# A change to a kernel

A Trainium2 kernel in raw Bass. Each change is traced through the code before it is run; then its result is given, and at the end why.

## The inputs

From the reference program:

~~~python
kernel_name = 'mk_cond_seq_d2_seqx_r4_787b85'
~~~

The reference program's inputs, by name, type and shape:

~~~text
x: float32 [2, 1024, 288]
cond_1152: float32 [2, 288]
L0_cond_W_qkv: float32 [288, 864]
L0_cond_b_qkv: float32 [864]
L0_cond_W_proj: float32 [288, 288]
L0_cond_b_proj: float32 [288]
L0_cond_W_fc1: float32 [288, 1152]
L0_cond_b_fc1: float32 [1152]
L0_cond_W_fc2: float32 [1152, 288]
L0_cond_b_fc2: float32 [288]
L0_cond_W_ada: float32 [288, 1728]
L0_cond_b_ada: float32 [1728]
L1_cond_w_adaln: float32 [288, 1728]
L1_cond_b_adaln: float32 [1728]
L1_cond_w_qkv: float32 [288, 864]
L1_cond_b_qkv: float32 [864]
L1_cond_w_proj: float32 [288, 288]
L1_cond_b_proj: float32 [288]
L1_cond_w_gate: float32 [288, 4]
L1_cond_w1: float32 [4, 288, 1152]
L1_cond_b1: float32 [4, 1152]
L1_cond_w2: float32 [4, 1152, 288]
L1_cond_b2: float32 [4, 288]
~~~

## The kernel

This version passes the check below. Parts that the changes do not touch are left out, as marked.

~~~python
from contextlib import ExitStack
import concourse.bass as bass
from concourse import mybir
ACT = mybir.ActivationFunctionType
ALU = mybir.AluOpType
AX_X = mybir.AxisListType.X
F32 = mybir.dt.float32
F32R = mybir.dt.float32r
BF16 = mybir.dt.bfloat16
ds = bass.ds
P = 128
B, SEQ, C, H = 2, 1024, 288, 16
D = C // H
FF = 4 * C
E = 4
TOKENS = B * SEQ
TILES = TOKENS // P
FULL = C // P
REST = C - FULL * P
KC = FULL + 1
NF = FF // P
BLK = 512
TPB = BLK // P
NBLK = TOKENS // BLK
HALVES = SEQ // BLK
EPS = 1e-6
SCALE = float(D) ** -0.5
HG = 4
GPB = H // HG
GROUPS = B * GPB
KT = SEQ // P
PARTS = ((0, 0), (1, 0), (0, 1))
STACK = len(PARTS) * REST
W_LO = slice(REST, 2 * REST)
H_LO = slice(2 * REST, STACK)
HI, LO, STK = 0, FULL, 2 * FULL
SLOT = 2 * FULL + 1
PASSES = [(k + FULL * wp, k + FULL * hp, P) for k in range(FULL) for wp, hp in PARTS] + [(STK, STK, STACK)]
CX = C + STACK - REST
CHUNK = [(0, P), (P, P), (2 * P, STACK)]
Q_TERMS, K_TERMS = (0, 0, 0, 1, 1, 2), (0, 1, 2, 0, 1, 0)
ROWS = len(Q_TERMS) * D
QK_HEADS = 2 * H
CHUNK_HEADS = P // D
QK_CHUNKS = -(-QK_HEADS // CHUNK_HEADS)
def chunk_rows(c):
    return min(CHUNK_HEADS, QK_HEADS - CHUNK_HEADS * c) * D
def chunk_pieces(c):
    heads = range(CHUNK_HEADS * c, min(CHUNK_HEADS * (c + 1), QK_HEADS))
    out = []
    for n in sorted({h // HG for h in heads}):
        own = [h for h in heads if h // HG == n]
        out.append(((own[0] - heads[0]) * D, len(own) * D, n // GPB, n % GPB, own[0] % HG * D))
    return out
def load_chunks(eng, dst, src, sem):
    for k in range(FULL):
        eng.dma_start(dst(k)[:], src[k * P:(k + 1) * P]).then_inc(sem, 16)
    for n in range(len(PARTS)):
        eng.dma_start(dst(FULL)[n * REST:(n + 1) * REST], src[FULL * P:C]).then_inc(sem, 16)
CHUNK_LOADS = FULL + len(PARTS)
def row(ap, n):
    return ap.rearrange("(o c) -> o c", o=1).broadcast_to([n, ap.shape[0]])
def scopes(nc, ctx, stage):
    def sb(name, shape, dt):
        return ctx.enter_context(nc.sbuf_tensor(f"{stage}_{name}", shape, dt))
    def banks(name, n, width=1):
        shape = [P, 512] if width == 1 else [P, width, 512]
        return [ctx.enter_context(nc.psum_tensor(f"{stage}_{name}{i}", shape, F32)) for i in range(n)]
    sems = []
    @ctx.callback
    def _():
        nc.clear_and_free_semaphores(sems)
        nc.all_engine_barrier()
    def sem(name):
        sems.append(nc.alloc_semaphore(name=f"{stage}_{name}"))
        return sems[-1]
    return sb, banks, sem
CK = C // 3
def modulation(nc, T, x, cond, layers):
    with ExitStack() as ctx:
        sb, banks, sem = scopes(nc, ctx, "ada")
# ... lines 82 to 92 left out
        ps = banks("ada", NA)
        psT = banks("adaT", 1)[0]
        psG = banks("gateP", 2)
# ... lines 96 to 112 left out
        def _(sp):
# ... lines 114 to 117 left out
            for l in range(2):
                sp.dma_start(w[l][:], layers[l].w_ada.rearrange("(k p) n -> p k n", p=CK)).then_inc(w_in[l], 16)
                sp.dma_start(brow[l][:], row(layers[l].b_ada, B)).then_inc(small_in, 16)
                for n, part in enumerate((2, 5)):
                    sp.dma_start(bgate[l][:, n, :], row(layers[l].b_ada[part * C:(part + 1) * C], P)
# ... lines 123 to 126 left out
        def _(pool):
# ... lines 128 to 132 left out
        def _(act):
# ... lines 134 to 136 left out
        def _(dve):
# ... lines 138 to 145 left out
            for l in range(2):
# ... lines 147 to 151 left out
                for n, part in enumerate((0, 1, 3, 4)):
                    c0 = part * C
                    nc.vector.tensor_scalar(acols[l][:, n, 0:FULL * P], arow[l][:, c0:c0 + FULL * P],
                                            float(n % 2), None, ALU.add)
                    tail = arow[l][:, c0 + FULL * P:c0 + C].rearrange("p (o c) -> p o c", o=1)
                    last = nc.vector.tensor_scalar(acols[l][:, n, FULL * P:CX].rearrange("p (o c) -> p o c", c=REST),
# ... lines 158 to 160 left out
                for j, (_, r) in enumerate(CHUNK):
# ... lines 162 to 171 left out
        def _(pe):
# ... lines 173 to 175 left out
            for l in range(2):
# ... lines 177 to 184 left out
                if l:
                    pe.wait_ge(cols_out, 1)
                pe.wait_ge(acols_ready, l + 1)
                for n in range(4):
                    for j, (c0, r) in enumerate(CHUNK):
                        at = (j * 4 + n) * B
                        last = nc.tensor.transpose(psT[0:r, at:at + B], acols[l][:, n, c0:c0 + r], T.ident[0:B, 0:B])
                last.then_inc(cols_ready, 1)
                for g, part in enumerate((2, 5)):
                    for b in range(B):
                        n = 4 * l + 2 * g + b
                        if n >= 2:
                            pe.wait_ge(gate_out, n - 1)
                        for j in range(KC):
                            last = nc.tensor.matmul(psG[n % 2][:, 0:C], screp[:, j, b, :],
                                                    w[l][:, j, part * C:(part + 1) * C],
                                                    start=(j == 0), stop=(j == KC - 1))
                        last.then_inc(gate_ready, 1)
def wait_alone(eng, sem, value, passed):
    eng.wait_ge(sem, value)
    eng.sem_inc(passed, 1)
class Norm:
    def __init__(self, sb, sem):
        self.stats = sb("bn_stats", [P, TPB, 6], F32)
        self.mv = sb("mean_var", [P, TPB, 2], F32)
        self.veps = sb("var_eps", [P, TPB], F32)
        self.std = sb("std", [P, TPB], F32)
        self.rstd = sb("rstd", [P, TPB], F32)
        self.xn = sb("x_normed", [P, TPB, CX], F32)
        self.h = sb("h_mod", [P, KC, BLK], F32)
        self.steps = sem("norm_steps")
        self.passed = sem("waits_passed")
        self.var_ready = sem("var_ready")
        self.std_ready = sem("std_ready")
        self.xn_ready = sem("xn_ready")
        self.xt_ready = sem("xt_ready")
        self.h_ready = sem("h_ready")
        self.hi_ready = sem("hi_ready")
        self.parts_ready = sem("parts_ready")
def norm_variance(nc, dve, N, X, i):
    for t in range(TPB):
        last = nc.vector.bn_stats(N.stats[:, t, :], X[:, ds(i * TPB + t, 1), :].rearrange("p o c -> p (o c)"))
    last.then_inc(N.steps, 1)
    wait_alone(dve, N.steps, i * 3 + 1, N.passed)
    for t in range(TPB):
        last = nc.vector.bn_aggr(N.mv[:, t, :], N.stats[:, t, :])
    last.then_inc(N.steps, 1)
    dve.wait_ge(N.steps, i * 3 + 2)
    nc.vector.tensor_scalar(N.veps[:], N.mv[:, :, 1], EPS, None, ALU.add).then_inc(N.var_ready, 1)
def norm_tiles(nc, dve, N, X, i):
    dve.wait_ge(N.std_ready, i + 1)
    nc.vector.reciprocal(N.rstd[:], N.std[:]).then_inc(N.steps, 1)
    dve.wait_ge(N.steps, i * 3 + 3)
    dve.wait_ge(N.xt_ready, (i + 1) * KC)
    for t in range(TPB):
        x = X[:, ds(i * TPB + t, 1), :]
        again = x[:, :, FULL * P:C].broadcast_to([P, len(PARTS) - 1, REST])
        nc.vector.tensor_scalar(N.xn[:, t, 0:C], x.rearrange("p o c -> p (o c)"),
                                N.mv[:, t, 0:1], N.rstd[:, t:t + 1], ALU.subtract, ALU.mult)
        last = nc.vector.tensor_scalar(N.xn[:, t, C:CX].rearrange("p (o c) -> p o c", c=REST), again,
                                       N.mv[:, t, 0:1], N.rstd[:, t:t + 1], ALU.subtract, ALU.mult)
    last.then_inc(N.xn_ready, 1)
def norm_transposes(nc, pe, N, T, psT, i):
    pe.wait_ge(N.xn_ready, i + 1)
    for j, (c0, r) in enumerate(CHUNK):
        pe.wait_ge(N.h_ready, i * KC + j + 1)
        for t in range(TPB):
            last = nc.tensor.transpose(psT[j][0:r, t * P:(t + 1) * P], N.xn[:, t, c0:c0 + r], T.ident[:])
        last.then_inc(N.xt_ready, 1)
def norm_root(nc, act, N, i):
    act.wait_ge(N.var_ready, i + 1)
    nc.scalar.activation(N.std[:], N.veps[:], ACT.Sqrt).then_inc(N.std_ready, 1)
def norm_modulate(nc, act, N, mod, which, psT, b, i):
    for j, (_, r) in enumerate(CHUNK):
        act.wait_ge(N.xt_ready, (i + 1) * KC + j + 1)
# ... lines 260 to 272 stand in the diff
        hi, lo, part = (HI + j, LO + j, slice(0, P)) if j < FULL else (STK, STK, W_LO)
        nc.vector.tensor_copy(w[0:r, hi, :], f32[0:r, j, :]).then_inc(whi, 1)
        eng.wait_ge(whi, j + 1)
        nc.vector.tensor_tensor(w[part, lo, :], f32[part, j, :], w[part, hi, :].bitcast(F32), ALU.subtract
                                ).then_inc(w_ready, 1)
def over_blocks(eng, body):
    with eng.Fori(0, NBLK - 1) as i:
        body(i, True)
    body(NBLK - 1, False)
def entry(i):
    return slice(i // HALVES, i // HALVES + 1) if isinstance(i, int) else ds(i // HALVES, 1)
def qkv_stage(nc, T, l, W):
    with ExitStack() as ctx:
        sb, banks, sem = scopes(nc, ctx, f"qkv{l}")
        wst = sb("wqkv_f32", [P, KC, 3 * C], F32)
        w = sb("wqkv_parts", [P, SLOT, 3 * C], F32R)
        bqk = sb("b_qk", [CHUNK_HEADS * D, QK_CHUNKS], F32)
        bv = sb("b_v", [P, C], F32)
        N = Norm(sb, sem)
        hT = sb("hT_parts", [P, SLOT, BLK], F32R)
        thirds = [sb(f"thirds{c}", [CHUNK_HEADS * D, 3, BLK], BF16) for c in range(QK_CHUNKS)]
        rest = [sb(f"rest{c}", [CHUNK_HEADS * D, BLK], F32) for c in range(QK_CHUNKS)]
        psT = banks("xT", KC)
        psQ = banks("qk", 2)
        psV = banks("v", 2)
        w_in = sem("w_in")
        b_in = sem("b_in")
        whi_ready = sem("whi_ready")
        w_ready = sem("w_ready")
        v_filled = sem("v_filled")
        qk_ready = sem("qk_ready")
        v_ready = sem("v_ready")
        v_out = sem("v_out")
        first_ready = sem("first_ready")
        rest_ready = sem("rest_ready")
        second_ready = sem("second_ready")
        thirds_ready = sem("thirds_ready")
        stored = [sem(f"stored{c}") for c in range(QK_CHUNKS)]
        pieces = [len(chunk_pieces(c)) for c in range(QK_CHUNKS)]
        block = ctx.enter_context(nc.Block())
        @block.sync
        def _(sp):
            load_chunks(sp, lambda k: wst[:, k, :], W.w_qkv, w_in)
            for c in range(QK_CHUNKS):
                r = chunk_rows(c)
                c0 = c * CHUNK_HEADS * D
                sp.dma_start(bqk[0:r, c:c + 1], W.b_qkv[c0:c0 + r].rearrange("(p o) -> p o", o=1)).then_inc(b_in, 16)
            sp.dma_start(bv[:], row(W.b_qkv[2 * C:3 * C], P)).then_inc(b_in, 16)
            with sp.Fori(0, B) as b:
# ... lines 322 to 328 stand in the diff
                                         ).then_inc(stored[c], 16)
            for c in range(QK_CHUNKS):
                sp.wait_ge(stored[c], 16 * pieces[c] * (NBLK + 1))
        @block.gpsimd
        def _(pool):
            v = T.V[:].rearrange("p g k (j d) -> p (g k j) d", j=HG)
            nc.gpsimd.memset(v[:, :, D:D + 1], 1.0).then_inc(v_filled, 1)
            nc.gpsimd.memset(v[:, :, D + 1:32], 0.0).then_inc(v_filled, 1)
# ... lines 337 to 350 stand in the diff
                    act.wait_ge(rest_ready, i * QK_CHUNKS + c + 1)
                    nc.scalar.activation(thirds[c][0:r, 1, :], rest[c][0:r, :], ACT.Identity
                                         ).then_inc(second_ready, 1)
                for c in range(QK_CHUNKS):
                    r = chunk_rows(c)
                    act.wait_ge(qk_ready, i * QK_CHUNKS + c + 1)
                    act.wait_ge(stored[c], (i + 1) * (16 * pieces[c]))
                    nc.scalar.activation(thirds[c][0:r, 0, :], psQ[c % 2][0:r, :], ACT.Identity,
                                         bias=bqk[0:r, c:c + 1]).then_inc(first_ready, 1)
                    if c:
                        second(c - 1)
                    if c == 1 and more:
                        norm_root(nc, act, N, i + 1)
# ... lines 364 to 369 stand in the diff
            dve.sem_inc(v_out, 2)
            dve.sem_inc(N.parts_ready, KC)
            norm_variance(nc, dve, N, T.X, 0)
            dve.wait_ge(w_in, 16 * CHUNK_LOADS)
            split_weight(nc, dve, w, wst, whi_ready, w_ready)
# ... lines 375 to 400 stand in the diff
                    dst = T.V[:, ds(b * GPB, GPB), ds(half * TPB + t, 1), :].rearrange(
                        "p g o (j d) -> p (g o) j d", j=HG)[:, :, :, 0:D]
                    nc.vector.tensor_tensor(dst, psV[t % 2][:, 0:C].rearrange("p (g j d) -> p g j d", g=GPB, j=HG),
                                            bv[:].rearrange("p (g j d) -> p g j d", g=GPB, j=HG),
                                            ALU.add).then_inc(v_out, 1)
            over_blocks(dve, body)
        @block.tensor
        def _(pe):
            pe.sem_inc(N.xt_ready, KC)
            norm_transposes(nc, pe, N, T, psT, 0)
            pe.wait_ge(w_ready, KC)
            def body(i, more):
                for c in range(QK_CHUNKS):
                    r = chunk_rows(c)
                    c0 = c * CHUNK_HEADS * D
                    if c >= 2:
                        pe.wait_ge(rest_ready, i * QK_CHUNKS + c - 1)
                    for n, (ws, hs, rows) in enumerate(PASSES):
                        if c == 0 and n % len(PARTS) == 0:
                            pe.wait_ge(N.parts_ready, (i + 1) * KC + n // len(PARTS) + 1)
                        last = nc.tensor.matmul(psQ[c % 2][0:r, :], w[0:rows, ws, c0:c0 + r], hT[0:rows, hs, :],
                                                start=(n == 0), stop=(n == len(PASSES) - 1))
                    last.then_inc(qk_ready, 1)
                if more:
                    norm_transposes(nc, pe, N, T, psT, i + 1)
                for t in range(TPB):
                    pe.wait_ge(v_out, i * TPB + t + 1)
                    for n, (ws, hs, rows) in enumerate(PASSES):
                        last = nc.tensor.matmul(psV[t % 2][:, 0:C], hT[0:rows, hs, t * P:(t + 1) * P],
                                                w[0:rows, ws, 2 * C:3 * C], start=(n == 0), stop=(n == len(PASSES) - 1))
                    last.then_inc(v_ready, 1)
                pe.wait_ge(rest_ready, i * QK_CHUNKS + QK_CHUNKS)
            over_blocks(pe, body)
SLOTS = 3
assert HG * HALVES * KT % SLOTS == 1
STEPS = HALVES * KT
ITEMS = HG * KT * 2
PER_STEP = [5, 5, 5, 4, 5, 4, 5, 4, 5, 4, 5, 4, 5, 4, 0, 0]
COPY_STEP, RECIP_STEP, SPREAD_STEP, DIVIDE_STEP = KT + 1, KT + 3, KT + 5, KT + 6
MAX_FIRST = [sum(PER_STEP[:s]) for s in range(STEPS)]
UNIT = 2
TURN_STEP = STEPS - 2
def attention_stage(nc, T, l, W):
    with ExitStack() as ctx:
        sb, banks, sem = scopes(nc, ctx, f"att{l}")
        QS = [sb(f"QS{s}", [P, HG, SEQ], BF16) for s in range(SLOTS)]
        KS = [sb(f"KS{s}", [P, HG, SEQ], BF16) for s in range(SLOTS)]
        VG = [sb(f"VG{s}", [P, KT, HG * 32], F32) for s in range(SLOTS)]
        PR = [sb(f"probs{s}", [P, HG, BLK], F32) for s in range(2)]
        mx = sb("mx", [P, HG * KT, 2], F32)
        negm = sb("neg_max", [P, HG * KT], F32)
        mrow = sb("neg_max_rows", [HG * KT, 2, P], BF16)
        OZ = [sb(f"OZ{s}", [P, BLK], F32) for s in range(HALVES)]
        sums = [sb(f"sums{s}", [P, HG * BLK // P], F32) for s in range(HALVES)]
        inv = [sb(f"inverse{s}", [P, HG * BLK // P], F32) for s in range(HALVES)]
        RR = [sb(f"inverse_rows{s}", [P, BLK], F32) for s in range(HALVES)]
        psS = banks("scores", SLOTS)
        psM = banks("for_max", SLOTS)
        psO = banks("out", HALVES)
        ones_in = sem("ones_in")
        loaded = [sem(f"loaded{s}") for s in range(SLOTS)]
        m_loaded = [sem(f"m_loaded{s}") for s in range(SLOTS)]
        scores_ready = sem("scores_ready")
        exp_done = sem("exp_done")
        pv_done = sem("pv_done")
        row_ready = sem("row_ready")
        row_read = sem("row_read")
        negm_ready = sem("negm_ready")
        mT_ready = sem("mT_ready")
        mhi_ready = sem("mhi_ready")
        mrow_ready = sem("mrow_ready")
        oz_ready = sem("oz_ready")
        rows_zero = sem("rows_zero")
        sums_in = [sem(f"sums_in{s}") for s in range(HALVES)]
        inv_ready = [sem(f"inv_ready{s}") for s in range(HALVES)]
# ... lines 476 to 480 left out
        def over_groups(eng, body):
            body(0, 0, 0)
            with eng.Fori(0, (GROUPS - 2) // SLOTS) as it:
# ... lines 484 to 498 left out
        def _(sp):
            def load(g, s):
                for n, (q, k) in enumerate(zip(Q_TERMS, K_TERMS)):
                    for dst, which, term in ((QS[s], 0, q), (KS[s], 1, k)):
                        src = T.qk_scr[g:g + 1, which, term] if isinstance(g, int) else T.qk_scr[ds(g, 1), which, term]
                        sp.dma_start(dst[n * D:(n + 1) * D, :, :], src.rearrange("o (j d) n -> d (o j) n", j=HG)
                                     ).then_inc(loaded[s], 16)
                src = T.V[:, g] if isinstance(g, int) else T.V[:, ds(g, 1)].rearrange("p o k n -> p (o k) n")
# ... lines 507 to 514 left out
            def turn_sums(g, half):
                rows = slice(D, P, 32)
                sp.wait_ge(oz_ready, g * 2 + half + 1)
                sp.dma_start(sums[half][:], OZ[half][rows, :]).then_inc(sums_in[half], 16)
# ... lines 519 to 521 left out
                sp.dma_start(RR[half][rows, :], inv[half][:]).then_inc(inv_in[half], 16)
# ... lines 523 to 525 left out
            for j in range(HG):
                for g in range(GPB):
                    h = g * HG + j
                    sp.dma_start(T.wp[32 * j:32 * j + D, g, :], W.w_proj[h * D:(h + 1) * D, :]).then_inc(wp_in, 16)
            sp.dma_start(T.wp[D:D + 1, 0, :], row(W.b_proj, 1)).then_inc(wp_in, 16)
# ... lines 531 to 545 left out
        def _(pool):
# ... lines 547 to 549 left out
        def _(act):
            act.sem_inc(exp_done, UNIT * SLOTS)
            def finish(g, half):
                act.wait_ge(pv_done, g * STEPS + (half + 1) * KT + 2)
                act.wait_ge(o_ready, g * 2 + half + 1)
                nc.scalar.activation(OZ[half][:], psO[half][:], ACT.Copy).then_inc(oz_ready, 1)
# ... lines 556 to 569 left out
        def _(dve):
            dve.sem_inc(row_read, SLOTS)
            dve.sem_inc(mrow_ready, 1)
            dve.sem_inc(o_ready, 2)
# ... lines 574 to 580 left out
            def rows_out(g, s, before):
# ... lines 582 to 586 left out
                nc.vector.tensor_tensor(mrow[:, 1, :], max_bank(s, ITEMS)[0:HG * KT, 0:P], mrow[:, 0, :], ALU.subtract
# ... lines 588 to 591 left out
            def divide(g, half):
                dve.wait_ge(z_ready, g * 2 + half + 1)
                dst = T.O[:, g] if isinstance(g, int) else T.O[:, ds(g, 1)].rearrange("p o n -> p (o n)")
                nc.vector.tensor_tensor(dst[:, half * BLK:(half + 1) * BLK], OZ[half][:], psO[half][:], ALU.mult
# ... lines 596 to 600 left out
            def body(g, s, use):
                ns = next_of(s, use)[0]
                for st in range(STEPS):
# ... lines 604 to 610 left out
                    for at, what in ((RECIP_STEP, recip), (DIVIDE_STEP, divide)):
                        if st == at - KT and not is_first(g):
                            what(g - 1, 1)
                        if st == at:
# ... lines 615 to 619 left out
        def _(pe):
            pe.sem_inc(pv_done, 2)
            def max_item(g, s, m):
                j, t, half = m // (2 * KT), m // 2 % KT, m % 2
                pe.wait_ge(row_read, g * ITEMS + m + 1)
                nc.tensor.matmul(max_bank(s, m)[:], QS[s][0:ROWS, j, t * P:(t + 1) * P],
                                 KS[s][0:ROWS, j, half * BLK:(half + 1) * BLK], start=True, stop=True
# ... lines 627 to 630 left out
            def scores(g, s, st, j):
                half, k = divmod(st, KT)
                pe.wait_ge(exp_done, g * (UNIT * HG * STEPS) + UNIT * (HG * st + j + 1))
                nc.tensor.matmul(score_bank(s, st, j)[:], KS[s][0:ROWS + 2, j, k * P:(k + 1) * P],
                                 QS[s][0:ROWS + 2, j, half * BLK:(half + 1) * BLK], start=True, stop=True
# ... lines 636 to 651 left out
            pe.wait_ge(loaded[0], LOADS)
            for m in range(ITEMS):
                max_item(0, 0, m)
            turn(0, 0)
            def body(g, s, use):
                ns, nuse = next_of(s, use)
                pe.wait_ge(m_loaded[s], 32 * (use + 1))
                if not is_last(g):
                    pe.wait_ge(loaded[ns], LOADS * (nuse + 1))
                    pe.wait_ge(mrow_ready, g + 2)
                for st in range(STEPS):
                    items = [] if is_last(g) else list(range(MAX_FIRST[st], MAX_FIRST[st] + PER_STEP[st]))
                    last = (g, s, st - 1) if st else None if is_first(g) else (g - 1, (s - 1) % SLOTS, STEPS - 1)
                    fronts = [[lambda: scores(g, s, st, 0), lambda: scores(g, s, st, 1)],
                              [lambda: scores(g, s, st, 2)], [lambda: last and weigh(*last, range(0, 2))],
                              [lambda: scores(g, s, st, 3), lambda: last and weigh(*last, range(2, HG))]]
                    for n, front in enumerate(fronts):
                        for one in front:
                            one()
                        for m in items[n:n + 1]:
                            max_item(g + 1, ns, m)
                    if st == TURN_STEP and not is_last(g):
                        turn(g + 1, ns)
                    for m in items[len(fronts):]:
                        max_item(g + 1, ns, m)
                    if st == SPREAD_STEP - KT and not is_first(g):
                        spread(g - 1, 1)
                    if st == SPREAD_STEP:
                        spread(g, 0)
            over_groups(pe, body)
            weigh(GROUPS - 1, (GROUPS - 1) % SLOTS, STEPS - 1)
            spread(GROUPS - 1, 1)
class Staging:
    def __init__(self, sb, sem):
        self.w1, self.w2 = sb("w1_f32", [P, FF], F32), sb("w2_f32", [P, NF // KC, C], F32)
        self.w1_in, self.w2_in = sem("w1_in"), sem("w2_in")
        self.w1_split, self.w2_split = sem("w1_split"), sem("w2_split")
        self.hi_ready = sem("w_hi_ready")
def load_expert(sp, S, W, e, n):
    w2 = W.w2[e].rearrange("(f p) n -> p f n", p=P)
    for k in range(KC):
        if n * KC + k:
            sp.wait_ge(S.w1_split, n * KC + k + 1)
        if k < FULL:
            sp.dma_start(S.w1[:], W.w1[e, k * P:(k + 1) * P]).then_inc(S.w1_in, 16)
        else:
            for m in range(len(PARTS)):
                sp.dma_start(S.w1[m * REST:(m + 1) * REST], W.w1[e, FULL * P:C]).then_inc(S.w1_in, 16)
        if n * KC + k:
            sp.wait_ge(S.w2_split, n * KC + k + 1)
        sp.dma_start(S.w2[:], w2[:, 3 * k:3 * k + 3, :]).then_inc(S.w2_in, 16)
def load_biases(sp, W, e, b1, b2, sem):
    sp.dma_start(b1[:], W.b1[e].rearrange("(f p) -> p f", p=P), allow_slow_non_contiguous=True).then_inc(sem, 16)
    sp.dma_start(b2[:], row(W.b2[e], P)).then_inc(sem, 16)
def split_expert(nc, pool, S, w1, w2, n):
    for k, (_, r) in enumerate(CHUNK):
        hi, lo, part = (HI + k, LO + k, slice(0, P)) if k < FULL else (STK, STK, W_LO)
        pool.wait_ge(S.w1_in, 16 * (n * CHUNK_LOADS + (k + 1 if k < FULL else CHUNK_LOADS)))
        nc.gpsimd.tensor_copy(w1[0:r, hi, :], S.w1[0:r]).then_inc(S.hi_ready, 1)
        pool.wait_ge(S.hi_ready, n * 2 * KC + 2 * k + 1)
        nc.gpsimd.tensor_tensor(w1[part, lo, :], S.w1[part], w1[part, hi, :].bitcast(F32), ALU.subtract
                                ).then_inc(S.w1_split, 1)
        if k == FULL:
            pool.wait_ge(S.w1_split, (n + 1) * KC + 1)
        f = slice(3 * k, 3 * k + 3)
        pool.wait_ge(S.w2_in, 16 * (n * KC + k + 1))
        nc.gpsimd.tensor_copy(w2[:, 0, f, :], S.w2[:]).then_inc(S.hi_ready, 1)
        pool.wait_ge(S.hi_ready, n * 2 * KC + 2 * k + 2)
        nc.gpsimd.tensor_tensor(w2[:, 1, f, :], S.w2[:], w2[:, 0, f, :].bitcast(F32), ALU.subtract
                                ).then_inc(S.w2_split, 1)
def project_stage(nc, T, l, W, moe):
    with ExitStack() as ctx:
        sb, banks, sem = scopes(nc, ctx, f"proj{l}")
        upd = sb("update", [P, TPB, C], F32)
# ... lines 726 to 734 stand in the diff
        bias_in = sem("bias_in")
        wg_in = sem("wg_in")
        wg_zero = sem("wg_zero")
        wghi_ready = sem("wghi_ready")
        wg_ready = sem("wg_ready")
        lg_ready = sem("lg_ready")
        lg_copied = sem("lg_copied")
        lgT_ready = sem("lgT_ready")
        lgT_read = sem("lgT_read")
        chain = sem("route_steps")
        ex_ready = sem("ex_ready")
        if moe:
            wgs = sb("w_gate_f32", [P, KC, P], F32)
            wg = sb("w_gate_parts", [P, SLOT, P], F32R)
            lg = sb("logits_sb", [E, BLK], F32)
            LG = sb("logits_all", [P, TILES, E], F32)
            rank = sb("rank", [P, TILES, E], F32)
            cmp = sb("cmp", [P, TILES], F32)
            top = sb("top", [P, TILES], F32)
            ex = sb("ex", [P, TILES, E], F32)
            den = sb("den", [P, TILES], F32)
        def over_inner_blocks(eng, body):
            body(0, False, True)
            with eng.Fori(1, NBLK - 1) as i:
                body(i, True, True)
            body(NBLK - 1, True, False)
        block = ctx.enter_context(nc.Block())
        @block.sync
        def _(sp):
            if moe:
                sp.wait_ge(wg_zero, 1)
                load_chunks(sp, lambda k: wgs[:, k, 0:E], W.w_gate, wg_in)
            load_expert(sp, S, W, 0, 0)
            load_biases(sp, W, 0, T.b1[0], T.b2[0], bias_in)
            sp.wait_ge(bias_in, 32)
        @block.gpsimd
        def _(pool):
            if moe:
                nc.gpsimd.memset(wgs[:], 0.0).then_inc(wg_zero, 1)
            pool.sem_inc(S.w1_split, 1)
            pool.sem_inc(S.w2_split, 1)
            split_expert(nc, pool, S, T.w1[0], T.w2[0], 0)
        @block.scalar
        def _(act):
            act.sem_inc(N.h_ready, KC)
            norm_root(nc, act, N, 0)
            def copy_logits(i):
                act.wait_ge(lg_ready, i + 1)
                nc.scalar.activation(lg[:], psL[0:E, :], ACT.Copy).then_inc(lg_copied, 1)
            def body(i, before, more):
                if more:
                    norm_root(nc, act, N, i + 1)
# ... lines 787 to 792 stand in the diff
                act.wait_ge(chain, 2)
                nc.scalar.activation(ex[:], ex[:], ACT.Exp).then_inc(ex_ready, 1)
        @block.vector
        def _(dve):
            dve.sem_inc(N.parts_ready, KC)
# ... lines 798 to 804 stand in the diff
                x = T.X[:, ds(i * TPB, TPB), :]
                nc.vector.tensor_tensor(x, x, upd[:], ALU.add).then_inc(added, 1)
                wait_alone(dve, added, i + 1, N.passed)
                norm_variance(nc, dve, N, T.X, i)
# ... lines 809 to 815 stand in the diff
                dve.wait_ge(wg_in, 16 * CHUNK_LOADS)
                split_weight(nc, dve, wg, wgs, wghi_ready, wg_ready)
# ... lines 818 to 824 stand in the diff
            if not moe:
                return
            copy_logits(NBLK - 1)
            dve.wait_ge(lgT_read, NBLK)
            n = 0
            def step(ins):
                nonlocal n
                n += 1
                ins.then_inc(chain, 1)
                dve.wait_ge(chain, n)
            step(nc.vector.tensor_reduce(top[:], LG[:], AX_X, ALU.max))
            step(nc.vector.tensor_tensor(ex[:], LG[:], top[:].rearrange("p (t o) -> p t o", o=1).broadcast_to([P, TILES, E]),
                                         ALU.subtract))
            step(nc.vector.memset(rank[:], 0.0))
            for a in range(E):
                for c in range(a + 1, E):
                    step(nc.vector.tensor_tensor(cmp[:], LG[:, :, a], LG[:, :, c], ALU.is_ge))
                    step(nc.vector.tensor_tensor(rank[:, :, c], rank[:, :, c], cmp[:], ALU.add))
                    step(nc.vector.scalar_tensor_tensor(out=rank[:, :, a], in0=rank[:, :, a], scalar=1.0, in1=cmp[:],
                                                        op0=ALU.add, op1=ALU.subtract))
            step(nc.vector.tensor_scalar(rank[:], rank[:], 2.0, None, ALU.is_lt))
            dve.wait_ge(ex_ready, 1)
            step(nc.vector.tensor_tensor(ex[:], ex[:], rank[:], ALU.mult))
            step(nc.vector.reduce_sum(den[:], ex[:], AX_X))
            step(nc.vector.reciprocal(den[:], den[:]))
            step(nc.vector.tensor_tensor(T.cw[:], ex[:], den[:].rearrange("p (t o) -> p t o", o=1).broadcast_to([P, TILES, E]),
                                         ALU.mult))
        @block.tensor
        def _(pe):
            pe.sem_inc(N.xt_ready, KC)
# ... lines 855 to 879 stand in the diff
            project(0)
            for i in range(NBLK):
                if i + 1 < NBLK:
                    project(i + 1)
                if moe and i:
                    logits(i - 1)
                norm_transposes(nc, pe, N, T, psT, i)
                if moe and i:
                    turn_logits(i - 1)
            if moe:
                logits(NBLK - 1)
                turn_logits(NBLK - 1)
def mlp_stage(nc, T, l, W, experts):
    with ExitStack() as ctx:
        sb, banks, sem = scopes(nc, ctx, f"mlp{l}")
        SETS = min(2, experts)
        RING = 3
        LAG = 2
        w1, w2, b1, b2 = T.w1, T.w2, T.b1, T.b2
        taken = 0
        def in_O(name, shape, dt):
            nonlocal taken
            n = shape[1] * (shape[2] if len(shape) == 3 else 1)
            ap = T.O[:].rearrange("p g n -> p (g n)")[:, taken:taken + n]
            taken += n
            return ap if len(shape) == 2 else ap.rearrange("p (a b) -> p a b", a=shape[1])
        if experts > 1:
            S = Staging(in_O, sem)
            w1 = [w1[0], sb("w1_parts1", [P, SLOT, FF], F32R)]
            w2 = [w2[0], sb("w2_parts1", [P, 2, NF, C], F32R)]
            b1 = [b1[0], sb("b1_1", [P, NF], F32)]
            b2 = [b2[0], sb("b2_1", [P, C], F32)]
        g32 = [in_O(f"gelu{n}", [P, BLK], F32) for n in range(RING)]
        upd = in_O("update", [P, TPB, C], F32)
        gb2 = in_O("gated_b2", [P, C], F32)
        hp = [sb(f"hidden_parts{n}", [P, 2, BLK], F32R) for n in range(RING)]
        psH = banks("hidden", RING)
        psY = banks("y", TPB)
        passed = sem("waits_passed")
        bias_in = [sem(f"bias_in{s}") for s in range(SETS)]
        bias_used = sem("bias_used")
        h_ready = sem("h_ready")
        gelu_ready = sem("gelu_ready")
        hi_ready = sem("hi_ready")
        parts_ready = sem("parts_ready")
        used = sem("hidden_used")
        y_read = sem("y_read")
        steps = sem("update_steps")
        def over_experts(eng, body):
            if experts == 1:
                body(0, 0, 0)
            else:
                with eng.Fori(0, experts // SETS) as it:
                    for s in range(SETS):
                        body(it * SETS + s, s, it)
        block = ctx.enter_context(nc.Block())
        @block.sync
        def _(sp):
            if experts > 1:
                sp.sem_inc(bias_in[0], 32)
            for e in range(1, experts):
                load_expert(sp, S, W, e, e - 1)
                if e >= SETS:
                    sp.wait_ge(bias_used, e - SETS + 1)
                load_biases(sp, W, e, b1[e % SETS], b2[e % SETS], bias_in[e % SETS])
        @block.gpsimd
        def _(pool):
            if experts > 1:
                pool.sem_inc(S.w1_split, 1)
                pool.sem_inc(S.w2_split, 1)
            for e in range(1, experts):
                if e >= SETS:
                    pool.wait_ge(used, (e - SETS + 1) * NBLK * NF + RING)
                split_expert(nc, pool, S, w1[e % SETS], w2[e % SETS], e - 1)
        @block.scalar
        def _(act):
            def body(e, s, use):
                if experts > 1:
                    act.wait_ge(bias_in[s], (use + 1) * 32)
                with act.Fori(0, NBLK) as i:
                    at = (e * NBLK + i) * NF
                    for f in range(NF):
                        act.wait_ge(h_ready, at + f + 1)
                        act.wait_ge(parts_ready, at + f + 1)
# ... lines 964 to 967 left out
        def _(dve):
            dve.sem_inc(parts_ready, RING)
            dve.sem_inc(y_read, TPB)
            def body(e, s, use):
                if experts > 1:
                    wait_alone(dve, bias_in[s], (use + 1) * 32, passed)
                with dve.Fori(0, NBLK) as i:
                    n = e * NBLK + i
                    gate = T.gate[l][:, 1, entry(i), :].rearrange("p o c -> p (o c)")
                    def weight(t):
                        return 1.0 if experts == 1 else \
                            T.cw[:, ds(i * TPB + t, 1), ds(e, 1)].rearrange("p t e -> p (t e)")
                    for f in range(NF):
                        dve.wait_ge(gelu_ready, n * NF + f + 1)
                        dve.wait_ge(used, n * NF + f + 1)
                        nc.vector.tensor_copy(hp[f % RING][:, 0, :], g32[f % RING][:]).then_inc(hi_ready, 1)
                        dve.wait_ge(hi_ready, n * NF + f + 1)
                        nc.vector.tensor_tensor(hp[f % RING][:, 1, :], g32[f % RING][:],
                                                hp[f % RING][:, 0, :].bitcast(F32), ALU.subtract
                                                ).then_inc(parts_ready, 1)
                        if f == NF // 2:
                            nc.vector.tensor_tensor(gb2[:], gate, b2[s][:], ALU.mult).then_inc(steps, 1)
                            dve.wait_ge(steps, n * 3 + 1)
                            for t in range(TPB):
                                x = T.X[:, ds(i * TPB + t, 1), :].rearrange("p o c -> p (o c)")
# ... lines 993 to 996 left out
                    for t in range(TPB):
                        nc.vector.scalar_tensor_tensor(out=upd[:, t, :], in0=psY[t][:, 0:C], scalar=weight(t), in1=gate,
                                                       op0=ALU.mult, op1=ALU.mult).then_inc(y_read, 1)
                    dve.wait_ge(y_read, n * TPB + 2 * TPB)
                    dve.wait_ge(steps, n * 3 + 2)
                    x = T.X[:, ds(i * TPB, TPB), :]
                    nc.vector.tensor_tensor(x, x, upd[:], ALU.add).then_inc(steps, 1)
                dve.sem_inc(bias_used, 1)
            over_experts(dve, body)
        @block.tensor
        def _(pe):
            pe.sem_inc(used, RING)
            def body(e, s, use):
# ... lines 1010 to 1012 left out
                with pe.Fori(0, NBLK) as i:
                    blk = e * NBLK + i
                    def up(f):
                        pe.wait_ge(parts_ready, blk * NF + f + 1)
                        for n, (ws, hs, rows) in enumerate(PASSES):
                            last = nc.tensor.matmul(psH[f % RING][:], w1[s][0:rows, ws, f * P:(f + 1) * P],
                                                    T.hT[0:rows, hs, ds(i * BLK, BLK)],
                                                    start=(n == 0), stop=(n == len(PASSES) - 1))
                        last.then_inc(h_ready, 1)
                    def down(f):
                        pe.wait_ge(parts_ready, blk * NF + f + 1 + RING)
                        for t in range(TPB):
                            if f == 0:
                                pe.wait_ge(y_read, blk * TPB + t + 1)
# ... lines 1027 to 1038 left out
def store_stage(nc, T, out):
    with ExitStack() as ctx:
        _, _, sem = scopes(nc, ctx, "store")
# ... lines 1042 to 1044 left out
        def _(sp):
# ... lines 1046 to 1060 left out
def program(nc, A, out):
# ... lines 1062 to 1064 left out
    with ExitStack() as ctx:
        sb = lambda name, shape, dt: ctx.enter_context(nc.sbuf_tensor(name, shape, dt))
        T = Shared()
        T.X = sb("X", [P, TILES, C], F32)
        T.ident = sb("ident", [P, P], F32)
        T.mod = [sb(f"mod{l}", [P, 4, KC, B], F32) for l in range(2)]
        T.gate = [sb(f"gate{l}", [P, 2, B, C], F32) for l in range(2)]
        T.cw = sb("expert_weights", [P, TILES, E], F32)
        T.sel = sb("sel", [P, P], F32)
        T.qk_scr = nc.dram_tensor("qk_thirds", (GROUPS, 2, 3, HG * D, SEQ), BF16).ap()
        modulation(nc, T, A["x"], A["cond_1152"], layers)
        selection(nc, T)
        for l, W in enumerate(layers):
            with ExitStack() as layer:
                own = lambda scope, name, shape, dt: scope.enter_context(nc.sbuf_tensor(f"{name}{l}", shape, dt))
                T.O = own(layer, "heads_out", [P, GROUPS, SEQ], F32)
                T.wp = own(layer, "w_proj", [P, GPB, C], F32)
# ... lines 1082 to 1086 left out
                with ExitStack() as scope:
                    T.hT = own(scope, "hT", [P, SLOT, TOKENS], F32R)
# ... lines 1089 to 1093 left out
                    mlp_stage(nc, T, l, W, experts=(1, E)[l])
        store_stage(nc, T, out)
def selection(nc, T):
    with ExitStack() as ctx:
        _, _, sem = scopes(nc, ctx, "sel")
# ... lines 1099 to 1101 left out
        def _(pool):
# ... lines 1103 to 1127 left out
~~~

## The check

Each version is built for the chip and then run in the instruction-level simulator with its race detector on. The run must end, and the outputs must be finite and agree with the reference within bounds. A version can fail by a data race, a semaphore race, a deadlock, NaN or inf, wrong values, a read of memory that it has not written, or a refusal by the build. The simulator fills memory that was never written with NaN and refuses most reads of bytes that still belong to an earlier tile. The race detector takes semaphore waits and drains, with what follows from them, as order. Queue order serves between TensorE's matmuls and transposes, except in the row-tile case below; on another engine it does not order a compute instruction's write after an earlier compute instruction's read, whatever the distance. It also counts as data races, when nothing orders them, two engines on one PSUM bank and 32-partition quadrant, reads included; two matmuls from different row tiles of one tiling mode into one bank and quadrant; and two Pool instructions in which different Q7 cores both read or both write the same 16 partitions, the cores being counted from each operand's start partition. A wait on an engine's compute instruction covers its earlier compute instructions. Most reads of SBUF or PSUM bytes last written under another tensor's name are refused, padding included.

## Change 1, to the kernel above

~~~diff
--- before.py
+++ after.py
@@ -260,13 +260,17 @@
         act.wait_ge(N.parts_ready, i * KC + j + 1)
         nc.scalar.activation(N.h[0:r, j, :], psT[j][0:r, :], ACT.Identity, scale=mod[0:r, which + 1, j, b],
                              bias=mod[0:r, which, j, b]).then_inc(N.h_ready, 1)
-def norm_split(nc, dve, N, hT, i):
+def part_places(j):
+    return ((HI + j, slice(0, P)), (LO + j, slice(0, P))) if j < FULL else ((STK, slice(0, STACK)), (STK, H_LO))
+def norm_high(nc, act, N, hT, i):
     for j, (_, r) in enumerate(CHUNK):
-        dve.wait_ge(N.h_ready, (i + 1) * KC + j + 1)
-        hi, lo, part = (HI + j, LO + j, slice(0, P)) if j < FULL else (STK, STK, H_LO)
-        nc.vector.tensor_copy(hT(hi, slice(0, r)), N.h[0:r, j, :]).then_inc(N.hi_ready, 1)
+        act.wait_ge(N.h_ready, (i + 1) * KC + j + 1)
+        nc.scalar.activation(hT(*part_places(j)[0]), N.h[0:r, j, :], ACT.Copy).then_inc(N.hi_ready, 1)
+def norm_low(nc, dve, N, hT, i):
+    for j in range(KC):
+        (hi, _), (lo, rows) = part_places(j)
         dve.wait_ge(N.hi_ready, i * KC + j + 1)
-        nc.vector.tensor_tensor(hT(lo, part), N.h[part, j, :], hT(hi, part).bitcast(F32), ALU.subtract
+        nc.vector.tensor_tensor(hT(lo, rows), N.h[rows, j, :], hT(hi, rows).bitcast(F32), ALU.subtract
                                 ).then_inc(N.parts_ready, 1)
 def split_weight(nc, eng, w, f32, whi, w_ready):
     for j, (_, r) in enumerate(CHUNK):
@@ -322,7 +326,7 @@
                 with sp.Fori(0, HALVES) as half:
                     i = b * HALVES + half
                     for c in range(QK_CHUNKS):
-                        sp.wait_ge(thirds_ready, i * QK_CHUNKS + c + 1)
+                        sp.wait_ge(thirds_ready, (i + 1) * QK_CHUNKS + c + 1)
                         for r0, r, qk, hg, off in chunk_pieces(c):
                             dst = T.qk_scr[ds(b * GPB + hg, 1), qk, :, off:off + r, ds(half * BLK, BLK)]
                             sp.dma_start(dst.rearrange("o t r n -> r (o t) n"), thirds[c][r0:r0 + r, :, :]
@@ -337,14 +341,23 @@
             nc.gpsimd.memset(T.ones_rows[:], 1.0).then_inc(v_filled, 1)
             nc.gpsimd.memset(T.wp[:], 0.0).then_inc(v_filled, 1)
             pool.wait_ge(v_filled, 4)
+            pool.sem_inc(thirds_ready, QK_CHUNKS)
+            with pool.Fori(0, NBLK) as i:
+                for c in range(QK_CHUNKS):
+                    r = chunk_rows(c)
+                    pool.wait_ge(second_ready, i * QK_CHUNKS + c + 1)
+                    nc.gpsimd.tensor_tensor(thirds[c][0:r, 2, :], rest[c][0:r, :], thirds[c][0:r, 1, :],
+                                            ALU.subtract).then_inc(thirds_ready, 1)
         @block.scalar
         def _(act):
+            hT_at = lambda slot, rows: hT[rows, slot, :]
             act.sem_inc(N.h_ready, KC)
-            act.wait_ge(b_in, 16 * (QK_CHUNKS + 1))
             for c in range(QK_CHUNKS):
                 act.sem_inc(stored[c], 16 * pieces[c])
             norm_root(nc, act, N, 0)
             norm_modulate(nc, act, N, T.mod[l], 0, psT, entry(0), 0)
+            norm_high(nc, act, N, hT_at, 0)
+            act.wait_ge(b_in, 16 * (QK_CHUNKS + 1))
             def body(i, more):
                 def second(c):
                     r = chunk_rows(c)
@@ -364,6 +377,8 @@
                 second(QK_CHUNKS - 1)
                 if more:
                     norm_modulate(nc, act, N, T.mod[l], 0, psT, entry(i + 1), i + 1)
+                    act.wait_ge(v_ready, (i + 1) * TPB)
+                    norm_high(nc, act, N, hT_at, i + 1)
             over_blocks(act, body)
         @block.vector
         def _(dve):
@@ -375,26 +390,19 @@
             norm_tiles(nc, dve, N, T.X, 0)
             dve.wait_ge(b_in, 16 * (QK_CHUNKS + 1))
             def body(i, more):
-                norm_split(nc, dve, N, lambda slot, rows: hT[rows, slot, :], i)
-                def third(c):
-                    r = chunk_rows(c)
-                    dve.wait_ge(second_ready, i * QK_CHUNKS + c + 1)
-                    nc.vector.tensor_tensor(thirds[c][0:r, 2, :], rest[c][0:r, :], thirds[c][0:r, 1, :],
-                                            ALU.subtract).then_inc(thirds_ready, 1)
+                norm_low(nc, dve, N, lambda slot, rows: hT[rows, slot, :], i)
                 for c in range(QK_CHUNKS):
                     r = chunk_rows(c)
                     dve.wait_ge(first_ready, i * QK_CHUNKS + c + 1)
+                    dve.wait_ge(thirds_ready, i * QK_CHUNKS + c + 1)
                     nc.vector.scalar_tensor_tensor(out=rest[c][0:r, :], in0=psQ[c % 2][0:r, :],
                                                    scalar=bqk[0:r, c:c + 1], in1=thirds[c][0:r, 0, :],
                                                    op0=ALU.add, op1=ALU.subtract
                                                    ).then_inc(rest_ready, 1)
-                    if c:
-                        third(c - 1)
                     if more and c == 0:
                         norm_variance(nc, dve, N, T.X, i + 1)
                     if more and c == 2:
                         norm_tiles(nc, dve, N, T.X, i + 1)
-                third(QK_CHUNKS - 1)
                 b, half = (i // HALVES, i % HALVES)
                 for t in range(TPB):
                     dve.wait_ge(v_ready, i * TPB + t + 1)
@@ -726,9 +734,9 @@
         N = Norm(sb, sem)
         S = Staging(sb, sem)
         psT = banks("xT", KC)
-        psP = banks("proj", 2)
+        psP = banks("proj", TPB)
         psL = banks("logits", 1)[0]
-        psLT = banks("logitsT", 1)[0]
+        psLT = psL[:, 0:TPB * E]
         proj_ready = sem("proj_ready")
         gated = sem("gated")
         added = sem("added")
@@ -787,6 +795,7 @@
                 if moe and before:
                     copy_logits(i - 1)
                 norm_modulate(nc, act, N, T.mod[l], 2, psT, entry(i), i)
+                norm_high(nc, act, N, lambda slot, rows: T.hT[rows, slot, ds(i * BLK, BLK)], i)
             over_inner_blocks(act, body)
             if moe:
                 copy_logits(NBLK - 1)
@@ -798,7 +807,7 @@
             def update(i):
                 for t in range(TPB):
                     dve.wait_ge(proj_ready, i * TPB + t + 1)
-                    nc.vector.tensor_tensor(upd[:, t, :], psP[t % 2][:, 0:C],
+                    nc.vector.tensor_tensor(upd[:, t, :], psP[t][:, 0:C],
                                             T.gate[l][:, 0, entry(i), :].rearrange("p o c -> p (o c)"), ALU.mult
                                             ).then_inc(gated, 1)
                 dve.wait_ge(gated, i * TPB + TPB)
@@ -809,7 +818,7 @@
                 norm_tiles(nc, dve, N, T.X, i)
             def copy_logits(i):
                 dve.wait_ge(lgT_ready, i + 1)
-                nc.vector.tensor_copy(LG[:, ds(i * TPB, TPB), :], psLT[:, 0:TPB * E].rearrange("p (t e) -> p t e", e=E)
+                nc.vector.tensor_copy(LG[:, ds(i * TPB, TPB), :], psLT.rearrange("p (t e) -> p t e", e=E)
                                       ).then_inc(lgT_read, 1)
             update(0)
             if moe:
@@ -818,7 +827,7 @@
             def body(i, before, more):
                 if more:
                     update(i + 1)
-                norm_split(nc, dve, N, lambda slot, rows: T.hT[rows, slot, ds(i * BLK, BLK)], i)
+                norm_low(nc, dve, N, lambda slot, rows: T.hT[rows, slot, ds(i * BLK, BLK)], i)
                 if moe and before:
                     copy_logits(i - 1)
             over_inner_blocks(dve, body)
@@ -855,25 +864,25 @@
             def project(i):
                 b, half = divmod(i, HALVES)
                 for t in range(TPB):
-                    if i * TPB + t >= 2:
-                        pe.wait_ge(gated, i * TPB + t - 1)
+                    if i:
+                        pe.wait_ge(gated, (i - 1) * TPB + t + 1)
                     at = half * BLK + t * P
                     for g in range(GPB):
-                        last = nc.tensor.matmul(psP[t % 2][:, 0:C], T.O[:, b * GPB + g, at:at + P], T.wp[:, g, :],
+                        last = nc.tensor.matmul(psP[t][:, 0:C], T.O[:, b * GPB + g, at:at + P], T.wp[:, g, :],
                                                 start=(g == 0), stop=(g == GPB - 1))
                     last.then_inc(proj_ready, 1)
             def logits(i):
                 pe.wait_ge(N.parts_ready, (i + 2) * KC)
                 if i == 0:
                     pe.wait_ge(wg_ready, KC)
+                else:
+                    pe.wait_ge(lgT_read, i)
                 for n, (ws, hs, rows) in enumerate(PASSES):
                     last = nc.tensor.matmul(psL[:], wg[0:rows, ws, :], T.hT[0:rows, hs, i * BLK:(i + 1) * BLK],
                                             start=(n == 0), stop=(n == len(PASSES) - 1))
                 last.then_inc(lg_ready, 1)
             def turn_logits(i):
                 pe.wait_ge(lg_copied, i + 1)
-                if i:
-                    pe.wait_ge(lgT_read, i)
                 for t in range(TPB):
                     last = nc.tensor.transpose(psLT[:, t * E:(t + 1) * E], lg[:, t * P:(t + 1) * P], T.ident[0:E, 0:E])
                 last.then_inc(lgT_ready, 1)
~~~

### Trace

1. The hunks, in order.
- `norm_split` on Vector becomes `norm_high` (Scalar, `hi_ready`) and `norm_low` (Vector, `parts_ready`), over `N.h` and hT.
- SP waits for `thirds_ready` QK_CHUNKS later.
- Pool gains the third-term loop, with a `thirds_ready` head start of 5.
- Scalar in qkv gains `norm_high` and a `v_ready` wait, and its `b_in` wait moves.
- Vector in qkv loses `third` and gains a `thirds_ready` wait.
- In the project stage, `psP` goes from 2 to 4 banks and `psLT` becomes a view of `psL`.
- Scalar there gains `norm_high`, Vector gets `psP[t]` and `norm_low`, and PE's `gated` and `lgT_read` waits change.

2. Constants: C=288, FULL=2, REST=32, KC=3, STACK=96, D=18, CHUNK_HEADS=7, QK_CHUNKS=5, NBLK=4, TPB=4. Chunk rows are 126 four times, then 72. CHUNK is 128, 128, 96 rows.

3. `part_places`: j=0 gives slots 0 and 2, j=1 gives 1 and 3, both on rows 0:128. j=2 gives slot 4, rows 0:96 for hi and 64:96 for lo. These equal the old `hi, lo, part`. `norm_high` reads `N.h[0:r]` with r=96 for j=2, so the shapes agree. Vector's two SBUF inputs both start at partition 64 there, in one quadrant. A Scalar Copy from fp32 SBUF to an F32R SBUF output is an ordinary ACTIVATE. The low part is computed from the stored high part, so the pair stays consistent. The Trainium skill does not say how a Scalar write rounds to F32R; that leaves a small doubt.

4. Is `N.h` safe? `h_ready` starts at 3, and modulate(i, j) brings it to 3(i+1)+j+1, exactly what `norm_high` waits for. `norm_low` waits `hi_ready` 3i+j+1, with no head start: for i=0, 1..3, and for i=3, 10..12. Its read of `N.h` follows modulate through the Scalar wait. Modulate(i+1) waits `parts_ready` 3(i+1)+j+1. With the head start of 3 this means `norm_low(i, j)` is complete, and through `hi_ready` also `norm_high(i, j)`. Both reads are covered.

5. Is the qkv hT overwritten while PE reads it? `norm_high(i+1)` follows `act.wait_ge(v_ready, (i + 1) * TPB)`. At i=0 that is 4, the last value matmul group of block 0, which also covers the earlier qk matmuls. `norm_low(i+1)` writes lo slots only after `hi_ready`, hence after that same wait. The overlap at slot 4 rows 64:96 is Scalar write, `hi_ready`, Vector write, `parts_ready`, PE read. The previous Vector lo write is covered by modulate's `parts_ready` wait. For block 0 nothing earlier has been read.

6. Can the new `v_ready` wait close a cycle? In block 0, PE runs five qk groups, transposes for block 1, then V groups. The transposes need `xn_ready` 2, from Vector's `norm_tiles` after c=2. That needs `std_ready` 2, from Scalar's root at c=1. V group t needs `v_out` t+1, with 2 given and the rest from Vector's drains after c=4. Vector needs nothing from `norm_high(1)` until its next body. Scalar therefore reaches `v_ready` 4. Block 2 behaves alike with 12, and block 3 has `more` false.

7. `thirds_ready`: Pool puts in 5, then third(i, c) makes 5(i+1)+c+1. SP waits precisely that: 6 for block 0 c=0, 25 for block 3 c=4. Vector waits 5i+c+1: at i=0 the values 1..5 are free, and at i=1 c=0 the value 6 means third(0,0) is complete. Thus `rest[c]` is not overwritten before Pool's read, nor before Scalar's `second`, which Pool awaited. Pool is the only incrementer.

8. Does Pool's write of plane 2 meet an outgoing DMA? Scalar waits `stored[c]` at 16·pieces·(i+1) before plane 0, and `second(c)` follows in its stream. Pool waits for that `second_ready`, so the DMA of block i-1 has landed. Plane 1 being rewritten against Pool's older read is covered too, since that DMA followed `thirds_ready`. Pool's operands are SBUF, rows from partition 0, so each core keeps its own partitions. Mixed fp32 and bf16 elementwise input touches no PSUM. `rest` is written by Vector and plane 1 by Scalar before `second_ready` fires.

9. Can Pool stall Vector for ever? Pool needs only `v_filled` 4 from its own memsets and Scalar's `second(i-1, c)`, all issued in body i-1. The final SP wait on `stored` is reachable. Moving `b_in` on Scalar is harmless: `bqk` is first read in the body, behind the wait.

10. Banks in project: 3+4+1=8, each 2 KiB, filling PSUM's eight. Attention likewise uses 3+3+2. `psLT` is columns 0:16 of `psL`, under the same tensor name.

11. `psP[t]`: project(1) t=0 waits `gated` 1, update(0)'s read of t=0. Project(3) t=3 waits 12, update(2)'s last read. Each write follows its bank's previous reader, and the first block needs none.

12. Shared bank `psL`. logits(i) writes, `lg_ready`, Scalar copies rows 0:4, `lg_copied`, `turn_logits(i)` writes 16 columns, `lgT_ready`, Vector reads, `lgT_read`. logits(i+1) now waits `lgT_read` i+1. No two engines overlap in the bank. The removed wait in `turn_logits` is implied by the one in logits of the same i, earlier on PE. Between the K=4 transposes and the full matmuls, both transitions pass through a wait on completion. `lg` is rewritten only after logits(i)'s `lgT_read`, which follows the older transposes. Transposes fill all 128 partitions of the columns Vector reads.

13. Does the earlier `lgT_read` wait deadlock? PE at i=1: project(2), logits(0), transposes(1), turn(0). At i=2: project(3), logits(1), needing `lgT_read` 1. Vector gives it in body(1) after update(2) and `norm_low(1)`. Update(2) needs project(2), plus `xt_ready` 9 from transposes(1). `norm_low(1)` needs Scalar's body(1), whose `copy_logits(0)` follows logits(0). All of that precedes logits(1). logits(2) needs 2, from body(2): update(3) needs `xt_ready` 12 from transposes(2), `copy_logits(1)` needs turn(1), both PE i=2. logits(3) needs 3, from body(3), after transposes(3) and turn(2). It ends.

14. Project's T.hT: each block has its own columns, Scalar writes hi and Vector lo. logits waits `parts_ready` 3(i+2), i.e. 6 for block 0, the complete `norm_low(0)`. Later use by the MLP is after the stage ends.

15. No fault has been found. The riskiest new access is Scalar's overwrite of the single qkv hT, closed by `act.wait_ge(v_ready, (i + 1) * TPB)`; next is the shared `psL` bank, closed by `pe.wait_ge(lgT_read, i)`. What remains is F32R rounding on Scalar. The forecast is a pass.

Verdict before the run: it passes the check (chance of passing: 86 in 100).

### Result

The version passed the check.

## Why change 1 passed

A near version failed with a data race:

~~~text
PsumBankConflict: PSUM bank conflict (core 0): DVE READ(proj1_proj0) and the earlier PE WRITE(proj1_proj0) both use PSUM bank 3, partitions 0-31, and nothing orders them: the earlier instruction is PE instruction #4675 and engine DVE is only synchronized with PE instructions through #4671.
Prior Instruction I-14672 :  PE Matmult out=[dt.float32@proj1_proj0_set:[[512, 128], [1, 288]]] in=[dt.float32@w_proj1_set+864:[[1152, 128], [1, 288]], dt.float32@heads_out1_set+7680:[[8192, 128], [1, 128]]] start_tensor_calc=False stop_tensor_calc=True tile_size=(128, 128) tile_position=(0, 0)  update:S[proj1_proj_ready]++1
[cut]
~~~

From that version to this one:

~~~diff
--- before.py
+++ after.py
@@ -737,5 +737,5 @@
         psP = banks("proj", TPB)
         psL = banks("logits", 1)[0]
-        psLT = psP[0][:, C:C + TPB * E]
+        psLT = psL[:, 0:TPB * E]
         proj_ready = sem("proj_ready")
         gated = sem("gated")
@@ -876,4 +876,6 @@
                 if i == 0:
                     pe.wait_ge(wg_ready, KC)
+                else:
+                    pe.wait_ge(lgT_read, i)
                 for n, (ws, hs, rows) in enumerate(PASSES):
                     last = nc.tensor.matmul(psL[:], wg[0:rows, ws, :], T.hT[0:rows, hs, i * BLK:(i + 1) * BLK],
@@ -882,6 +884,4 @@
             def turn_logits(i):
                 pe.wait_ge(lg_copied, i + 1)
-                if i:
-                    pe.wait_ge(lgT_read, i)
                 for t in range(TPB):
                     last = nc.tensor.transpose(psLT[:, t * E:(t + 1) * E], lg[:, t * P:(t + 1) * P], T.ident[0:E, 0:E])
~~~

The easiest place to break is the logits transpose's PSUM bank. Here `psLT` is `psL[:, 0:TPB * E]`. Its bank is written by `logits(i)` and `turn_logits(i)` and read by Scalar and Vector. `pe.wait_ge(lgT_read, i)` in `logits` keeps the next matmuls behind Vector's read. `lg_ready`, `lg_copied` and `lgT_ready` order the other turns.

The near version put `psLT` in columns 288 to 303 of `psP[0]`. Its message names a Vector read of `proj1_proj0` against a matmul with offsets 864 = 3·288 and 7680 = 7·1024 + 512. That is g=3 of `project(3)`, t=0. The read is likely `copy_logits(0)`. `project(3)` waits only for `gated` 9, which `update(2)` reaches before Vector arrives at `copy_logits(0)`. Vector's order through #4671 fits the last transpose of `turn_logits(0)`, just ahead of the four matmuls ending at #4675. The `lgT_read` wait stood in `turn_logits`, too late for `project`.

The deciding rule is the check's and the message's: two engines on one bank and quadrant need order, even at disjoint columns. The Trainium skill's PSUM page says such a collision raises a hardware error on trn2. In this version `psP[t]` holds only projection results, so `gated` covers every reader. `psL` without the moved wait was not run.

The trace in hindsight. The forecast was right. Step 12 decided it by following `psL` through all four semaphores; step 11 adds that each `psP[t]` write follows its previous reader, with `gated` 1 for `project(1)` t=0 and 12 for `project(3)` t=3. Step 13 shows the earlier wait closes no cycle: `logits(1)` needs `lgT_read` 1, given in Vector's body(1). The pass settles, for this check, step 3's doubt about Scalar writing F32R; it settles nothing about that rounding on a chip. The mixed fp32 and bf16 Pool subtraction in step 8 was accepted too.

To carry over. When a small PSUM result moves into another tensor's bank, list every reader and writer of the whole bank and check that each next writer waits for the last reader on another engine, because a semaphore for other columns of that bank may be reached before that read.
